# A change to a kernel

A Trainium2 kernel in Tile for eight cores. Each change is traced through the code before it is run; then its result is given, and at the end why.

## The inputs

From the reference program:

~~~python
kernel_name = 'mk_macaron_d1_jaxref_r4_5dcc6d'
~~~

The reference program's inputs, by name, type and shape, before any split over the cores:

~~~text
L0_attn_x: bfloat16 [2, 2048, 256]
L0_attn_Wq: bfloat16 [256, 256]
L0_attn_bq: bfloat16 [256]
L0_attn_Wk: bfloat16 [256, 256]
L0_attn_bk: bfloat16 [256]
L0_attn_Wv: bfloat16 [256, 256]
L0_attn_bv: bfloat16 [256]
L0_attn_Wo: bfloat16 [256, 256]
L0_attn_bo: bfloat16 [256]
L0_ffn_router_w: bfloat16 [4, 256]
L0_ffn_rn_g: bfloat16 [256]
L0_ffn_rn_b: bfloat16 [256]
L0_ffn_w1: bfloat16 [4, 256, 512]
L0_ffn_ln_g: bfloat16 [4, 512]
L0_ffn_ln_b: bfloat16 [4, 512]
L0_ffn_w2: bfloat16 [4, 512, 256]
L0_ffn_on_g: bfloat16 [256]
L0_ffn_on_b: bfloat16 [256]
~~~

## The kernel

This version passes the check below.

~~~python
import numpy as np
import ml_dtypes
from contextlib import ExitStack
import concourse.bass as bass
import concourse.tile as tile
from concourse import mybir
from concourse.libnrt import TRN2_NUM_CORES_PER_NODE, PhysicalAddress, get_dma_mask_from_physical, logical_to_physical_core_id
BF = mybir.dt.bfloat16
F32 = mybir.dt.float32
AF = mybir.ActivationFunctionType
ALU = mybir.AluOpType
AX = mybir.AxisListType
P = 128
D = 256
E = 4
HF = 512
NT = 4
EPS = 1e-5
def input_shard_spec():
    return {"L0_attn_x": ("core_a", ("core_b", "hbm"), None)}
N_ENG = 8
def _route(logical, node):
    phys = logical_to_physical_core_id(logical, node, trn_type="TRN2")
    rank = logical % 8
    root = logical_to_physical_core_id(logical - rank, node, trn_type="TRN2")
    legal = get_dma_mask_from_physical(phys, root)
    eng = [e for e in range(16) if legal >> e & 1][:N_ENG]
    assert len(eng) == N_ENG, (len(eng), phys, root)
    pa = PhysicalAddress.from_phys(root)
    return phys, (rank, pa.rid, pa.pnc, sum(1 << e for e in eng))
def _routes():
    tables = [dict(_route(lg, node) for lg in range(TRN2_NUM_CORES_PER_NODE)) for node in range(2)]
    same = tables[0] == tables[1]
    n = TRN2_NUM_CORES_PER_NODE * (1 if same else 2)
    def pick(arm):
        return tables[0 if same else arm.node_id_4 & 1][arm.pa.phys]
    return n, pick
def _consts():
    ident = np.eye(P)
    causal = (np.arange(P)[:, None] <= np.arange(P)[None, :]).astype(np.float64)
    blk = (np.arange(P)[:, None] // 16 == np.arange(P)[None, :] // 16).astype(np.float64)
    e0 = np.zeros((P, P))
    e0[0, :] = 1.0
    rt = (np.arange(P)[:, None] % 16 == np.arange(16)[None, :]).astype(np.float64)
    c = np.concatenate([ident, causal, blk, e0, rt], axis=1)
    return c.astype(ml_dtypes.bfloat16)
def _prefix_tables():
    out = np.zeros((8, P, P))
    for me in range(8):
        for r in range(8):
            if r // 4 == me // 4 and r < me:
                for n in range(16):
                    out[me, r * 16 + n, n::16] = 1.0
    return out.astype(ml_dtypes.bfloat16)
def kernel(tc, ins, outs):
    nc = tc.nc
    out = outs[0]
    x_d = ins["L0_attn_x"]
    consts_d = nc.inline_tensor(_consts(), name="consts")
    pref_d = nc.inline_tensor(_prefix_tables(), name="prefix")
    nc.scalar.preload_act_table_set("natural_log_exp_and_others")
    with ExitStack() as ctx:
        cp = ctx.enter_context(tc.tile_pool(name="cp", bufs=1))
        wk = ctx.enter_context(tc.tile_pool(name="wk", bufs=2))
        ps = ctx.enter_context(tc.tile_pool(name="ps", bufs=1, space=bass.MemoryType.PSUM))
        def bank(tag):
            return ps.tile([P, 512], F32, tag=tag, name=tag, bufs={"m": 4, "o": 2, "y": 2}[tag])
        def tbank(tag):
            return bank(tag)[:].bitcast(BF)
        pinned = [False]
        def mm(*args, **kw):
            i = nc.tensor.matmul(*args, **kw)
            if pinned[0]:
                tc.keep_in_program_order(i)
        def tr(*args, **kw):
            i = nc.tensor.transpose(*args, **kw)
            if pinned[0]:
                tc.keep_in_program_order(i)
        xb = cp.tile([P, NT, D], BF, name="xb")
        nc.sync.dma_start(out=xb[:], in_=x_d[0].rearrange("(t p) d -> p t d", p=P))
        cst = cp.tile([P, 4 * P + 16], BF, name="cst")
        nc.scalar.dma_start(out=cst[:], in_=consts_d[:, :])
        ident, causal, blk, e0 = (cst[:, i * P:(i + 1) * P] for i in range(4))
        rt = cst[:, 512:528]
        prm = cp.tile([16, P], BF, name="prm")
        nc.scalar.dma_start(out=prm[0:8], in_=ins["L0_ffn_router_w"].rearrange("e (k p) -> (e k) p", p=P))
        bt = cp.tile([P, HF], BF, name="bt")
        nc.scalar.dma_start(out=bt[:].rearrange("(e q) h -> e q h", q=32)[:, 0], in_=ins["L0_ffn_ln_b"][:, :])
        w1 = cp.tile([P, E, 2, HF], BF, name="w1")
        gb = cp.tile([P, E, HF], BF, name="gb")
        for e in range(E):
            nc.sync.dma_start(out=w1[:, e], in_=ins["L0_ffn_w1"][e].rearrange("(k p) h -> p k h", p=P))
            nc.sync.dma_start(out=gb[:, e], in_=ins["L0_ffn_ln_g"][e].partition_broadcast(P))
        nc.gpsimd.dma_start(out=prm[8:10], in_=ins["L0_ffn_rn_g"].rearrange("(k p) -> k p", p=P))
        nc.gpsimd.dma_start(out=prm[10:12], in_=ins["L0_ffn_rn_b"].rearrange("(k p) -> k p", p=P))
        nc.gpsimd.dma_start(out=prm[12:14], in_=ins["L0_attn_bq"].rearrange("(k p) -> k p", p=P))
        nc.gpsimd.dma_start(out=prm[14:16], in_=ins["L0_attn_bk"].rearrange("(k p) -> k p", p=P))
        w2 = cp.tile([P, E, 4, D], BF, name="w2")
        nc.sync.dma_start(out=w2[:].rearrange("p e c d -> p (e c) d"), in_=ins["L0_ffn_w2"].rearrange("e (c p) d -> p (e c) d", p=P))
        ong = cp.tile([P, D], BF, name="ong")
        onb = cp.tile([P, D], BF, name="onb")
        bob = cp.tile([P, D], BF, name="bob")
        nc.sync.dma_start(out=ong[:], in_=ins["L0_ffn_on_g"][:].partition_broadcast(P))
        nc.sync.dma_start(out=onb[:], in_=ins["L0_ffn_on_b"][:].partition_broadcast(P))
        nc.sync.dma_start(out=bob[:], in_=ins["L0_attn_bo"][:].partition_broadcast(P))
        wat = cp.tile([P, 4, 2, D], BF, name="wat")
        for i, n in enumerate(("Wk", "Wv", "Wq", "Wo")):
            nc.sync.dma_start(out=wat[:, i], in_=ins["L0_attn_" + n].rearrange("(o p) d -> p o d", p=P))
        kvb = cp.tile([P, 512], BF, name="kvb")
        nc.sync.dma_start(out=kvb[:, 0:256], in_=ins["L0_attn_bk"][:].partition_broadcast(P))
        nc.sync.dma_start(out=kvb[:, 256:512], in_=ins["L0_attn_bv"][:].partition_broadcast(P))
        pid = nc.sync.partition_id()
        rw = cp.tile([P, P], BF, name="rw")
        nc.sync.dma_start(out=rw[:], in_=pref_d[bass.ds(pid, 1), :, :].rearrange("o p f -> (o p) f"))
        zero = cp.tile([P, 512], BF, name="zero")
        nc.vector.memset(zero[:], 0.0)
        eps_t = cp.tile([P, 1], F32, name="eps_t")
        nc.vector.memset(eps_t[:], EPS)
        ones = cp.tile([P, 1], BF, name="ones")
        nc.vector.memset(ones[:], 1.0)
        rneg = cp.tile([P, E, P], BF, name="rneg")
        amat = cp.tile([P, E, P], BF, name="amat")
        nc.vector.memset(rneg[:], 0.0)
        for e in range(E):
            nc.vector.memset(rneg[32 * e:32 * e + 1, e], -1.0)
        stdt = cp.tile([P, 4, 2, P], BF, name="stdt")
        nc.vector.memset(stdt[:].rearrange("p a j q -> p (a j q)"), 0.0)
        onef = cp.tile([P, P], F32, name="onef")
        nc.vector.memset(onef[:], 1.0 / D)
        thr = cp.tile([P, 4, 4], F32, name="thr")
        nc.gpsimd.memset(thr[:], 0.0)
        for i in range(1, 4):
            nc.gpsimd.memset(thr[:, i, 0:i], 1e-37)
        def rsqrt(dst, src, scale=1.0):
            n = src.shape[-1]
            ln = wk.tile([P, n], F32, tag="ln%d" % n, name="ln", bufs=3)
            nc.scalar.activation(out=ln[:], in_=src, func=AF.Ln, bias=eps_t[:], scale=scale)
            nc.scalar.activation(out=dst, in_=ln[:], func=AF.Exp, scale=-0.5)
        def ln_a(src, hf):
            ts = [2 * hf, 2 * hf + 1]
            st = wk.tile([P, 2, 6], F32, tag="st", name="st")
            mv = wk.tile([P, 2, 2], F32, tag="mv", name="mv")
            r1 = wk.tile([P, 2], F32, tag="r1", name="r1")
            for j, t in enumerate(ts):
                nc.vector.bn_stats(out=st[:, j], in_=src[:, t])
                nc.vector.bn_aggr(out=mv[:, j], in_=st[:, j])
            rsqrt(r1[:], mv[:, :, 1])
            h = wk.tile([P, 2, D], BF, tag="h", name="h")
            for j, t in enumerate(ts):
                nc.vector.tensor_scalar(out=h[:, j], in0=src[:, t], scalar1=mv[:, j, 0:1], scalar2=r1[:, j:j + 1], op0=ALU.subtract, op1=ALU.mult)
            return h, mv, r1
        def ln_b(h, n=0):
            hT = wk.tile([P, 2, 256], BF, tag="hT", name="hT")
            tb = bank("m")
            warm(tb, n)
            tp = tb[:].bitcast(BF)
            for j in range(2):
                for k in range(2):
                    tr(tp[:, k * 256 + j * P:k * 256 + (j + 1) * P], h[:, j, k * P:(k + 1) * P], ident)
            nc.scalar.copy(out=hT[:].rearrange("p a b -> p (a b)"), in_=tp[:, 0:512])
            return hT
        def ln_ratio(mv, r1):
            u = wk.tile([P, 2], F32, tag="u", name="u")
            ratio = wk.tile([P, 2], F32, tag="ratio", name="ratio")
            nc.vector.tensor_tensor(out=u[:], in0=mv[:, :, 1], in1=r1[:], op=ALU.mult)
            nc.vector.tensor_tensor(out=u[:], in0=u[:], in1=r1[:], op=ALU.mult)
            rsqrt(ratio[:], u[:])
            return ratio
        def gather(cc, i, ts, x3, allx, outv):
            sl = slice(ts[0], ts[-1] + 1)
            n_arms, arms = _routes()
            for arm in tc.SwitchCoreId([mybir.EngineType.Pool, mybir.EngineType.SP], n=n_arms):
                rank, rid, pnc, mask = arms(arm)
                if rank == 0:
                    cc.wait_entry_barrier(synchronizes=[allx[:, :, sl]])
                    nc.sync.dma_start(out=outv[:, 0, sl], in_=x3[:, sl])
                    cc.wait_inc(cc.sems[i], 7 * N_ENG, acquire=[allx[:, 1:8, sl]])
                    for t in ts:
                        nc.sync.dma_start(out=outv[:, 1:8, t], in_=allx[:, 1:8, t])
                else:
                    cc.remote_dma(allx[:, rank, sl], x3[:, sl], remote_sem=cc.sems[i], pid=pnc, routing_id=rid, dma_engine_mask=mask)
        def warm(b, n):
            for i in range(n):
                mm(b[:], lhsT=zero[:, 0:P], rhs=zero[:], start=True, stop=True)
        for i in range(7):
            warm(bank("m"), 1)
        wc = cp.tile([P, E, 2, HF], BF, name="wc")
        w1g = cp.tile([P, E, 2, HF], BF, name="w1g")
        mneg = cp.tile([P, E, 2], F32, name="mneg")
        def prep_w(e):
            for k in range(2):
                wp = bank("m")
                if k == 0:
                    mm(wp[:], lhsT=amat[:, e], rhs=w1[:, e, 0], start=True, stop=True)
                else:
                    mm(wp[:], lhsT=rneg[:, e], rhs=w1[:, e, 0], start=True, stop=False)
                    mm(wp[:], lhsT=ident, rhs=w1[:, e, 1], start=False, stop=True)
                uc = wk.tile([P, HF], BF, tag="uc", name="uc", bufs=4)
                nc.scalar.activation(out=uc[:], in_=wp[:], func=AF.Copy, scale=-1.0 / HF, accum_out=mneg[:, e, k:k + 1])
                if e == 0:
                    nc.vector.scalar_tensor_tensor(out=w1g[:, e, k], in0=wp[:], scalar=mneg[:, e, k:k + 1], in1=gb[:, e], op0=ALU.add, op1=ALU.mult)
                nc.gpsimd.tensor_scalar(out=wc[:, e, k], in0=uc[:], scalar1=-float(HF), scalar2=mneg[:, e, k:k + 1], op0=ALU.mult, op1=ALU.add)
                if e:
                    nc.vector.tensor_tensor(out=w1g[:, e, k], in0=wc[:, e, k], in1=gb[:, e], op=ALU.mult)
            row = slice(32 * e, 32 * e + 1)
            nc.gpsimd.tensor_copy(out=w1g[row, e, 0], in_=bt[row])
        def spread(hT, eng):
            hx = wk.tile([P, E, 256], BF, tag="hx", name="hx")
            eng.tensor_copy(out=hx[:], in_=hT[:, 0:1].to_broadcast([P, E, 256]))
            return hx
        xT = cp.tile([P, 2, 512], BF, name="xT")
        xtp = tbank("m")
        for t in range(NT):
            for k in range(2):
                tr(xtp[:, k * 512 + t * P:k * 512 + (t + 1) * P], xb[:, t, k * P:(k + 1) * P], ident)
        h0 = ln_a(xb, 0)
        nc.scalar.copy(out=xT[:].rearrange("p a b -> p (a b)"), in_=xtp[:, 0:1024])
        hT0 = ln_b(h0[0])
        nc.vector.tensor_tensor(out=amat[:], in0=rneg[:], in1=ident.unsqueeze(1).to_broadcast([P, E, P]), op=ALU.add)
        prep_w(0)
        par = cp.tile([P, 2], F32, name="par")
        h1 = ln_a(xb, 1)
        hT1 = ln_b(h1[0])
        hx0 = spread(hT0, nc.vector)
        nc.vector.tensor_reduce(out=par[:], in_=blk.rearrange("p (g j f) -> p j g f", j=2, f=16), axis=AX.XY, op=ALU.max)
        prf = cp.tile([P, 16], F32, name="prf")
        prb = cp.tile([P, 12], BF, name="prb")
        wrf = prf[:, 0:8].rearrange("p (e k) -> p k e", k=2)
        wrb = prb[:, 0:8].rearrange("p (e k) -> p k e", k=2)
        rnb = prb[:, 10:12]
        bqkf = prf[:, 12:16].rearrange("p (a k) -> p a k", k=2)
        wg = cp.tile([P, 2, E], F32, name="wg")
        cb = cp.tile([P, 8], F32, name="cb")
        wgc = cp.tile([P, 2, E], F32, name="wgc")
        whl = cp.tile([P, 2, 2, E], BF, name="whl")
        bkp = cp.tile([P, 2], F32, name="bkp")
        ong5 = cp.tile([P, D], F32, name="ong5")
        onb5 = cp.tile([P, D], F32, name="onb5")
        def params(i):
            if i == 0:
                prt = tbank("m")
                tr(prt[:, 0:16], prm[:], ident[0:16, 0:16])
                nc.vector.tensor_copy(out=prf[:], in_=prt[:, 0:16])
                nc.vector.tensor_copy(out=prb[:], in_=prf[:, 0:12])
                for k in range(2):
                    nc.vector.tensor_scalar(out=wg[:, k], in0=wrf[:, k], scalar1=prf[:, 8 + k:9 + k], scalar2=None, op0=ALU.mult)
                nc.vector.tensor_scalar(out=bkp[:], in0=bqkf[:, 1], scalar1=par[:, 1:2], scalar2=None, op0=ALU.mult)
            if i == 1:
                cb_ps = bank("m")
                for k in range(2):
                    mm(cb_ps[:, 0:4], lhsT=rnb[:, k:k + 1].to_broadcast([P, P]), rhs=wrb[:, k], start=(k == 0), stop=(k == 1))
                for k in range(2):
                    mm(cb_ps[:, 4:8], lhsT=onef[:], rhs=wg[:, k], start=(k == 0), stop=(k == 1))
                nc.vector.tensor_copy(out=cb[:], in_=cb_ps[:, 0:8])
                nc.vector.tensor_tensor(out=wgc[:], in0=wg[:], in1=cb[:, 4:8].unsqueeze(1).to_broadcast([P, 2, E]), op=ALU.subtract)
                nc.vector.tensor_copy(out=whl[:, 0], in_=wgc[:])
                nc.vector.tensor_tensor(out=whl[:, 1], in0=wgc[:], in1=whl[:, 0], op=ALU.subtract)
        ln1 = [(hT0, hx0, lambda: ln_ratio(h0[1], h0[2]), h0[2]), (hT1, None, lambda: ln_ratio(h1[1], h1[2]), h1[2])]
        params(0)
        prep_w(1)
        params(1)
        x0b = cp.tile([P, NT, D], F32, name="x0b")
        def base1():
            nc.gpsimd.tensor_scalar(out=ong5[:], in0=ong[:], scalar1=0.5, scalar2=0.0, op0=ALU.mult, op1=ALU.add)
            nc.gpsimd.tensor_scalar(out=onb5[:], in0=onb[:], scalar1=0.5, scalar2=0.0, op0=ALU.mult, op1=ALU.add)
            for t in range(NT):
                nc.gpsimd.tensor_tensor(out=x0b[:, t], in0=xb[:, t], in1=onb5[:], op=ALU.add)
        def ffn(get_ln, src_b5, done, first, flush=None, hooks=[]):
            hx, aas, gts, lns, accs, grs, vps = {}, {}, {}, {}, {}, {}, {}
            hss, obs = [], {}
            def var(hf, e, js, tag="m"):
                if hf not in vps:
                    vps[hf] = wk.tile([P, 2, E, 2], F32, tag="var", name="var")
                raw = first and hf == 0
                for j in js:
                    vp = bank(tag)
                    on_act = j == 1 and (e < 2 or not raw)
                    wv = w1 if raw and not on_act else wc
                    for k in range(2):
                        mm(vp[:], lhsT=lns[hf][0][:, k, j * P:(j + 1) * P], rhs=wv[:, e, k], start=(k == 0), stop=(k == 1))
                    if on_act:
                        sq = wk.tile([P, HF], BF, tag="sq", name="sq")
                        nc.scalar.activation(out=sq[:], in_=vp[:], func=AF.Square, scale=HF ** -0.5, accum_out=vps[hf][:, j, e, 1:2])
                    else:
                        sv = wk.tile([P, 6], F32, tag="sv", name="sv", bufs=4)
                        nc.vector.bn_stats(out=sv[:], in_=vp[:])
                        nc.vector.bn_aggr(out=vps[hf][:, j, e], in_=sv[:])
            def std_a(hf):
                ph = hf if first else 2 + hf
                ln = wk.tile([P, 8], F32, tag="lns", name="lns")
                nc.scalar.activation(out=ln[:], in_=vps[hf][:, :, :, 1].rearrange("p j e -> p (j e)"), func=AF.Ln, bias=eps_t[:], scale=1.0)
                if hf == 0:
                    nc.scalar.activation(out=stdt[:, ph].rearrange("p j (e q) -> p j e q", q=32)[:, :, :, 0], in_=ln[:].rearrange("p (j e) -> p j e", j=2), func=AF.Exp, scale=0.5)
                gr = wk.tile([P, 2, E], F32, tag="gr", name="gr")
                nc.scalar.activation(out=gr[:].rearrange("p j e -> p (j e)"), in_=ln[:], func=AF.Exp, scale=-0.5)
                grs[hf] = gr
            def std_b(hf):
                ph = hf if first else 2 + hf
                sb = bank("m")
                if ph == 2:
                    warm(sb, 3)
                sp = sb[:].bitcast(BF)
                for j in range(2):
                    tr(sp[:, j * P:(j + 1) * P], stdt[:, ph, j], ident)
                for e in range(E):
                    row = slice(32 * e, 32 * e + 1)
                    dst = hss[0][row, e, 0] if hf else hx[0][row, e]
                    if e % 2:
                        nc.vector.tensor_copy(out=dst, in_=sp[row, 0:256])
                    else:
                        nc.scalar.copy(out=dst, in_=sp[row, 0:256])
            def prescale():
                hT = lns[1][0]
                sc = wk.tile([P, 2, E], BF, tag="sc", name="sc")
                nc.vector.tensor_tensor(out=sc[:], in0=grs[1][:], in1=gts[1][:], op=ALU.mult)
                hs = wk.tile([P, E, 2, 256], BF, tag="hs", name="hs")
                hss.append(hs)
                for p in range(2):
                    sp = bank("m")
                    for i in range(2):
                        for j in range(2):
                            mm(sp[:, (i * 2 + j) * P:(i * 2 + j + 1) * P], lhsT=sc[:, j, 2 * p + i:2 * p + i + 1].to_broadcast([P, P]), rhs=ident, start=True, stop=True)
                    sx = wk.tile([P, 2, 256], BF, tag="sx", name="sx")
                    nc.scalar.copy(out=sx[:].rearrange("p a f -> p (a f)"), in_=sp[:])
                    for i in range(2):
                        nc.vector.tensor_tensor(out=hs[:, 2 * p + i], in0=hT[:], in1=sx[:, i:i + 1].to_broadcast([P, 2, 256]), op=ALU.mult)
            def scales(hf):
                nc.vector.tensor_tensor(out=grs[hf][:], in0=grs[hf][:], in1=gts[hf][:], op=ALU.mult)
            def w1_part(u):
                hf, e = divmod(u, 4)
                hT = lns[hf][0]
                a = wk.tile([P, 4, 256], BF, tag="a", name="a", bufs=4)
                aas[u] = a
                for b in range(2):
                    hid = bank("m")
                    if not first and u == 0 and b == 0:
                        warm(hid, 2)
                    for cc in range(2):
                        c = 2 * b + cc
                        mm(hid[:, cc * 256:(cc + 1) * 256], lhsT=w1g[:, e, 1, c * P:(c + 1) * P], rhs=hss[0][:, e, 1] if hf else hT[:, 1], start=True, stop=False)
                        mm(hid[:, cc * 256:(cc + 1) * 256], lhsT=w1g[:, e, 0, c * P:(c + 1) * P], rhs=hss[0][:, e, 0] if hf else hx[0][:, e], start=False, stop=True)
                    dst = a[:, 2 * b:2 * b + 2].rearrange("p c f -> p (c f)")
                    if b == 0 or u in (0, 4, 5, 6, 7):
                        nc.scalar.activation(out=dst, in_=hid[:], func=AF.Relu)
                    else:
                        nc.vector.tensor_scalar(out=dst, in0=hid[:], scalar1=0.0, scalar2=None, op0=ALU.max)
            def router(hf):
                hT, _, get_ratio, r1 = lns[hf]
                ratio = get_ratio()
                lgp = bank("y")
                for j in range(2):
                    n = 0
                    for k in range(2):
                        lhs = xT[:, k, (2 * hf + j) * P:(2 * hf + j + 1) * P] if first else hT[:, k, j * P:(j + 1) * P]
                        for s in range(2):
                            mm(lgp[:, j * 4:(j + 1) * 4], lhsT=lhs, rhs=whl[:, s, k], start=(n == 0), stop=(n == 3))
                            n += 1
                if first:
                    rr = wk.tile([P, 2], F32, tag="rr", name="rr")
                    nc.vector.tensor_tensor(out=rr[:], in0=ratio[:], in1=r1[:], op=ALU.mult)
                else:
                    rr = ratio
                lg = wk.tile([P, 2, E], F32, tag="lg", name="lg")
                nc.vector.tensor_tensor(out=lg[:], in0=lgp[:, 0:8].rearrange("p (t e) -> p t e", e=4), in1=rr[:].unsqueeze(2).to_broadcast([P, 2, E]), op=ALU.mult)
                nc.vector.tensor_tensor(out=lg[:], in0=lg[:], in1=cb[:, 0:4].unsqueeze(1).to_broadcast([P, 2, E]), op=ALU.add)
                mx = wk.tile([P, 2], F32, tag="mx", name="mx")
                nc.vector.tensor_reduce(out=mx[:], in_=lg[:], axis=AX.X, op=ALU.max)
                nc.vector.tensor_tensor(out=lg[:], in0=lg[:], in1=mx[:].unsqueeze(2).to_broadcast([P, 2, E]), op=ALU.subtract)
                ex = wk.tile([P, 2, E], F32, tag="ex", name="ex")
                nc.scalar.activation(out=ex[:], in_=lg[:], func=AF.Exp)
                df = wk.tile([P, 2, 4, 4], F32, tag="df", name="df")
                for j in range(2):
                    nc.vector.tensor_tensor(out=df[:, j], in0=lg[:, j].unsqueeze(2).to_broadcast([P, 4, 4]), in1=lg[:, j].unsqueeze(1).to_broadcast([P, 4, 4]), op=ALU.subtract)
                nc.vector.tensor_tensor(out=df[:], in0=df[:], in1=thr[:].unsqueeze(1).to_broadcast([P, 2, 4, 4]), op=ALU.is_ge)
                wins = wk.tile([P, 2, E], F32, tag="wins", name="wins")
                nc.vector.tensor_reduce(out=wins[:], in_=df[:], axis=AX.X, op=ALU.add)
                zs = wk.tile([P, 2], F32, tag="zs", name="zs")
                nc.vector.tensor_reduce(out=zs[:], in_=ex[:], axis=AX.X, op=ALU.add)
                gt = wk.tile([P, 2, E], F32, tag="gt", name="gt")
                nc.vector.scalar_tensor_tensor(out=gt[:], in0=wins[:], scalar=2.5, in1=ex[:], op0=ALU.is_ge, op1=ALU.mult)
                s2 = wk.tile([P, 2], F32, tag="s2", name="s2")
                nc.vector.tensor_reduce(out=s2[:], in_=gt[:], axis=AX.X, op=ALU.add)
                nc.vector.scalar_tensor_tensor(out=s2[:], in0=zs[:], scalar=1e-8, in1=s2[:], op0=ALU.mult, op1=ALU.add)
                nc.vector.reciprocal(out=s2[:], in_=s2[:])
                nc.vector.tensor_tensor(out=gt[:], in0=gt[:], in1=s2[:].unsqueeze(2).to_broadcast([P, 2, E]), op=ALU.mult)
                gts[hf] = gt
                if hf:
                    nc.vector.tensor_copy(out=stdt[:, hf if first else 2 + hf].rearrange("p j (e q) -> p j e q", q=32)[:, :, :, 0], in_=gt[:])
            def w2_sum(u, j):
                e, a = u - 4, aas[u]
                if e == 0:
                    obs[j] = bank("o")
                for c in range(4):
                    mm(obs[j][:, 0:256], lhsT=a[:, c, j * P:(j + 1) * P], rhs=w2[:, e, c], start=(e == 0 and c == 0), stop=(e == 3 and c == 3))
            def out_ln(j):
                st = wk.tile([P, 6], F32, tag="sto", name="sto")
                mv = wk.tile([P, 2], F32, tag="mvo", name="mvo")
                r1 = wk.tile([P, 1], F32, tag="r1p", name="r1p")
                acc = wk.tile([P, D], F32, tag="acco", name="acco")
                nc.vector.bn_stats(out=st[:], in_=obs[j][:, 0:256])
                nc.vector.bn_aggr(out=mv[:], in_=st[:])
                rsqrt(r1[:], mv[:, 1:2])
                nc.vector.scalar_tensor_tensor(out=acc[:], in0=obs[j][:, 0:256], scalar=mv[:, 0:1], in1=ong5[:], op0=ALU.subtract, op1=ALU.mult)
                done(2 + j, acc[:], r1[:], src_b5)
            def w2_part(u):
                hf, e = divmod(u, 4)
                if e == 0:
                    accs[hf] = wk.tile([P, 2, D], F32, tag="acc", name="acc")
                acc, gt, a = accs[hf], grs[hf], aas[u]
                ob = bank("o")
                os_ = [ob[:, 0:256], ob[:, 256:512]]
                for j in range(2):
                    for c in range(4):
                        mm(os_[j], lhsT=a[:, c, j * P:(j + 1) * P], rhs=w2[:, e, c], start=(c == 0), stop=(c == 3))
                for j in range(2):
                    if e == 0:
                        nc.scalar.activation(out=acc[:, j], in_=os_[j], func=AF.Copy, scale=gt[:, j, e:e + 1])
                    elif e < 3:
                        tmp = wk.tile([P, D], F32, tag="tmp", name="tmp", bufs=4)
                        nc.scalar.activation(out=tmp[:], in_=os_[j], func=AF.Copy, scale=gt[:, j, e:e + 1])
                        nc.gpsimd.tensor_tensor(out=acc[:, j], in0=tmp[:], in1=acc[:, j], op=ALU.add)
                    else:
                        nc.vector.scalar_tensor_tensor(out=acc[:, j], in0=os_[j], scalar=gt[:, j, e:e + 1], in1=acc[:, j], op0=ALU.mult, op1=ALU.add)
                if e == 3:
                    st = wk.tile([P, 2, 6], F32, tag="st", name="st")
                    mv = wk.tile([P, 2, 2], F32, tag="mv", name="mv")
                    r1 = wk.tile([P, 2], F32, tag="r1o", name="r1o")
                    for j in range(2):
                        nc.vector.bn_stats(out=st[:, j], in_=acc[:, j])
                        nc.vector.bn_aggr(out=mv[:, j], in_=st[:, j])
                    rsqrt(r1[:], mv[:, :, 1])
                    for j in range(2):
                        nc.vector.scalar_tensor_tensor(out=acc[:, j], in0=acc[:, j], scalar=mv[:, j, 0:1], in1=ong5[:], op0=ALU.subtract, op1=ALU.mult)
                        done(j, acc[:, j], r1[:, j:j + 1], src_b5)
                    flush([0, 1])
            pinned[0] = False
            lns[0] = get_ln(0)
            if first:
                lns[1] = get_ln(1)
                for e in range(E):
                    var(0, e, [0], "oy"[e % 2])
                hx[0] = lns[0][1]
                for e in (2, 3, 0, 1):
                    var(0, e, [1], "oy"[e % 2])
                std_a(0)
                std_b(0)
                prep_w(2)
                router(0)
                scales(0)
                prep_w(3)
            else:
                hx[0] = lns[0][1]
                for e in range(E):
                    var(0, e, [0, 1])
                lns[1] = get_ln(1)
                std_a(0)
                std_b(0)
                router(0)
                scales(0)
            pinned[0] = True
            w1_part(0)
            var(1, 0, [0, 1])
            w1_part(1)
            var(1, 1, [0, 1])
            w2_part(0)
            router(1)
            var(1, 2, [0, 1])
            w1_part(2)
            w2_part(1)
            if first:
                base1()
            var(1, 3, [0, 1])
            std_a(1)
            w1_part(3)
            w2_part(2)
            prescale()
            for f in hooks:
                f()
            w2_part(3)
            std_b(1)
            w1_part(4)
            for u in (4, 5):
                w1_part(u + 1)
                w2_sum(u, 0)
                w2_sum(u, 1)
            w1_part(7)
            for j in range(2):
                w2_sum(6, j)
                w2_sum(7, j)
                out_ln(j)
                if not first:
                    flush([2 + j])
            if first:
                flush([2, 3])
        x1 = cp.tile([P, NT, D], F32, name="x1")
        x1o = cp.tile([P, NT, D], F32, name="x1o")
        def done1(t, acc, r1, b5):
            if r1 is None:
                nc.gpsimd.tensor_tensor(out=x1[:, t], in0=acc, in1=b5[:, t], op=ALU.add)
            else:
                nc.vector.scalar_tensor_tensor(out=x1[:, t], in0=acc, scalar=r1, in1=b5[:, t], op0=ALU.mult, op1=ALU.add)
        ve = cp.tile([P, NT, 2, 8, 2, 16], BF, name="ve")
        nc.gpsimd.memset(ve[:], 0.0)
        wt = cp.tile([P, 2, 4, D], BF, name="wt")
        def attn_weights():
            for ic in range(2):
                tp = tbank("m")
                for i in range(4):
                    for oc in range(2):
                        tr(tp[:, (i * 2 + oc) * P:(i * 2 + oc + 1) * P], wat[:, i, oc, ic * P:(ic + 1) * P], ident)
                nc.scalar.copy(out=wt[:, ic].rearrange("p i d -> p (i d)"), in_=tp[:, 0:1024])
        kv = cp.tile([P, NT, 512], BF, name="kv")
        qT = cp.tile([P, 2, 512], BF, name="qT")
        kT = cp.tile([P, 2, 2, 512], BF, name="kT")
        pfx = cp.tile([P, NT + 1, 2, P], BF, name="pfx")
        mine = cp.tile([16, D], BF, name="mine")
        every = cp.tile([P, D], BF, name="every")
        yT = cp.tile([P, 2, 512], BF, name="yT")
        mp = cp.tile([P, 2, D], BF, name="mp")
        pfxT = cp.tile([P, 2, 2, P], BF, name="pfxT")
        blk2 = blk.unsqueeze(1).to_broadcast([P, 2, P])
        hTs = {}
        lna = {}
        def attn_lna(ts):
            hf = ts[0] // 2
            lna[hf] = ln_a(x1, hf)[0]
        def attn_lnb(hf):
            hTs[hf] = ln_b(lna[hf], 2 * hf)
        def attn_kv(hf):
            hT = hTs[hf]
            for j in range(2):
                t = 2 * hf + j
                pt = bank("m")
                if hf and not j:
                    warm(pt, 2)
                for k in range(2):
                    mm(pt[:], lhsT=hT[:, k, j * P:(j + 1) * P], rhs=wt[:, k, 0:2].rearrange("p i d -> p (i d)"), start=(k == 0), stop=(hf == 1 and k == 1))
                if hf == 0:
                    mm(pt[:], lhsT=e0, rhs=kvb[:], start=False, stop=True)
                    nc.scalar.copy(out=kv[:, t], in_=pt[:])
                else:
                    nc.vector.tensor_tensor(out=kv[:, t], in0=pt[:], in1=kvb[:], op=ALU.add)
                vv = kv[:, t, 256:512].rearrange("p (g j f) -> p g j f", j=2, f=16)
                for jj in range(2):
                    nc.gpsimd.tensor_copy(out=ve[:, t, jj, :, jj], in_=vv[:, :, jj])
        def attn_send_a():
            sp = bank("m")
            for c in range(2):
                for t in range(NT):
                    mm(sp[:, c * P:(c + 1) * P], lhsT=kv[:, t, 256 + c * P:256 + (c + 1) * P], rhs=kv[:, t, c * P:(c + 1) * P], start=(t == 0), stop=(t == NT - 1))
            nc.vector.tensor_tensor(out=pfxT[:, 1], in0=sp[:, 0:256].rearrange("p (c f) -> p c f", c=2), in1=blk2, op=ALU.mult)
        def attn_send_b():
            cps = bank("m")
            mm(cps[0:16, 0:256], lhsT=rt, rhs=pfxT[:, 1].rearrange("p c f -> p (c f)"), start=True, stop=True)
            nc.vector.tensor_copy(out=mine[:], in_=cps[0:16, 0:256])
            inc = cc.remote_dma_broadcast_einops(every[:], mine[:], remote_sem=recv, repeat="R p f -> S (R p) f")
            cc.wait_inc(recv, inc, acquire=[every[:]])
        def attn_qk(hf):
            hT = hTs[hf]
            tok = slice(hf * 256, (hf + 1) * 256)
            pqk = [bank("m"), bank("m")]
            for c in range(2):
                for i, w in ((0, 0), (1, 2)):
                    for k in range(2):
                        mm(pqk[c][:, i * 256:(i + 1) * 256], lhsT=wt[:, k, w, c * P:(c + 1) * P], rhs=hT[:, k], start=(k == 0), stop=(k == 1))
            def on_act(c):
                nc.scalar.activation(out=kT[:, c, 1, tok], in_=pqk[c][:, 0:256], func=AF.Identity, bias=bkp[:, c:c + 1], scale=par[:, 1:2])
            def on_dve(c):
                nc.vector.tensor_scalar(out=kT[:, c, 0, tok], in0=pqk[c][:, 0:256], scalar1=bqkf[:, 1, c:c + 1], scalar2=par[:, 0:1], op0=ALU.add, op1=ALU.mult)
            on_act(0)
            nc.scalar.activation(out=qT[:, 0, tok], in_=pqk[0][:, 256:512], func=AF.Identity, bias=bqkf[:, 0, 0:1], scale=1.0)
            on_dve(1)
            on_dve(0)
            on_act(1)
            nc.scalar.activation(out=qT[:, 1, tok], in_=pqk[1][:, 256:512], func=AF.Identity, bias=bqkf[:, 0, 1:2], scale=1.0)
        def attn_state(hf):
            for n in ((1, 2) if hf == 0 else (3,)):
                sp = bank("m")
                for c in range(2):
                    for t in range(n):
                        mm(sp[:, c * P:(c + 1) * P], lhsT=kv[:, t, c * P:(c + 1) * P], rhs=kv[:, t, 256 + c * P:256 + (c + 1) * P], start=(t == 0), stop=(t == n - 1))
                nc.vector.tensor_tensor(out=pfx[:, n], in0=sp[:, 0:256].rearrange("p (c f) -> p c f", c=2), in1=blk2, op=ALU.mult)
        ams = {}
        def attn_scores(t):
            tok = slice(t * P, (t + 1) * P)
            scs = [bank("m" if g < 2 else "oy"[t % 2]) for g in range(4)]
            warm(scs[0], (4, 1, 2, 1)[t])
            for c in range(2):
                for j in range(2):
                    for g in range(4):
                        rows = slice(g * 32, (g + 1) * 32)
                        mm(scs[g][:, (c * 2 + j) * P:(c * 2 + j + 1) * P], lhsT=kT[rows, c, j, tok], rhs=qT[rows, c, tok], start=True, stop=True)
            for g in (2, 0, 3, 1):
                am = wk.tile([P, 4, P], BF, tag="am%d" % g, name="am")
                ams[t, g] = am
                if g < 2:
                    nc.vector.tensor_tensor(out=am[:], in0=scs[g][:].rearrange("p (a f) -> p a f", a=4), in1=causal.unsqueeze(1).to_broadcast([P, 4, P]), op=ALU.mult)
                else:
                    nc.scalar.copy(out=am[:].rearrange("p a f -> p (a f)"), in_=scs[g][:])
                    nc.gpsimd.affine_select(out=am[:], in_=am[:], pattern=[[0, 4], [1, P]], compare_op=ALU.is_ge, fill=0.0, base=0, channel_multiplier=-1)
        def attn_y(t):
            tok = slice(t * P, (t + 1) * P)
            yp = bank("y")
            warm(yp, 1)
            if t:
                for c in range(2):
                    mm(yp[:, c * P:(c + 1) * P], lhsT=pfx[:, t, c], rhs=qT[:, c, tok], start=(c == 0), stop=False, skip_group_check=True)
            for c in range(2):
                for j in range(2):
                    for g in range(4):
                        rows = slice(g * 32, (g + 1) * 32)
                        mm(yp[rows, c * P:(c + 1) * P], lhsT=ve[:, t, j, c * 4 + g].rearrange("p j f -> p (j f)"), rhs=ams[t, g][:, c * 2 + j], start=(t == 0 and c == 0 and j == 0), stop=(c == 1 and j == 1), skip_group_check=True)
            nc.scalar.copy(out=yT[:, :, tok], in_=yp[:, 0:256].rearrange("p (c f) -> p c f", c=2))
        def attn_out(hf):
            pt = bank("y")
            for j in range(2):
                t = 2 * hf + j
                sl = slice(j * D, (j + 1) * D)
                for c in range(2):
                    mm(pt[:, sl], lhsT=yT[:, c, t * P:(t + 1) * P], rhs=wt[:, c, 3], start=(c == 0), stop=False)
                mm(pt[:, sl], lhsT=e0, rhs=bob[:], start=False, stop=True)
            ts = slice(2 * hf, 2 * hf + 2)
            nc.vector.tensor_tensor(out=x1o[:, ts].rearrange("p t d -> p (t d)"), in0=pt[:], in1=x1[:, ts].rearrange("p t d -> p (t d)"), op=ALU.add)
        with tc.collective(replica_groups=[list(range(8))], shared_outs=[every[:]], sems=1) as cc:
            (recv,) = cc.sems
            ffn(lambda hf: ln1[hf], x0b, done1, True, attn_lna, [attn_weights])
            attn_lnb(0)
            attn_kv(0)
            attn_qk(0)
            with tc.high_priority():
                attn_lnb(1)
                attn_kv(1)
            attn_qk(1)
            with tc.high_priority():
                attn_send_a()
            attn_scores(0)
            with tc.high_priority():
                attn_send_b()
            attn_scores(1)
            attn_state(0)
            attn_y(0)
            attn_y(1)
        attn_scores(2)
        attn_state(1)
        attn_scores(3)
        attn_out(0)
        attn_y(2)
        attn_y(3)
        x2 = cp.tile([P, NT, D], F32, name="x2")
        x2b = cp.tile([P, NT, D], F32, name="x2b")
        gps = bank("m")
        warm(gps, 2)
        mm(gps[:, 0:256], lhsT=rw[:], rhs=every[:], start=True, stop=True)
        nc.vector.tensor_tensor(out=pfxT[:, 0], in0=gps[:, 0:256].rearrange("p (c f) -> p c f", c=2), in1=blk2, op=ALU.mult)
        attn_out(1)
        mps = [bank("o"), bank("o")]
        warm(mps[0], 2)
        for c in range(2):
            mm(mps[c][:, 0:D], lhsT=pfxT[:, 0, c], rhs=wt[:, c, 3], start=True, stop=True)
        nc.scalar.copy(out=mp[:, 0], in_=mps[0][:, 0:D])
        nc.vector.tensor_copy(out=mp[:, 1], in_=mps[1][:, 0:D])
        lnx = {}
        for hf in range(2):
            for j in range(2):
                pt = bank("m")
                t = 2 * hf + j
                for c in range(2):
                    mm(pt[:, j * D:(j + 1) * D], lhsT=qT[:, c, t * P:(t + 1) * P], rhs=mp[:, c], start=(c == 0), stop=(c == 1))
                nc.vector.tensor_tensor(out=x2[:, t], in0=pt[:, j * D:(j + 1) * D], in1=x1o[:, t], op=ALU.add)
            lnx[hf] = ln_a(x2, hf)
        def ln2(hf):
            h, mv, r1 = lnx[hf]
            hT = ln_b(h, 0 if hf else 6)
            return hT, None if hf else spread(hT, nc.vector), lambda: ln_ratio(mv, r1), r1
        def base2():
            for t in range(NT):
                nc.gpsimd.tensor_tensor(out=x2b[:, t], in0=x2[:, t], in1=onb5[:], op=ALU.add)
        x3 = cp.tile([P, NT, D], BF, name="x3")
        def done2(t, acc, r1, b5):
            if r1 is None:
                nc.gpsimd.tensor_tensor(out=x3[:, t], in0=acc, in1=b5[:, t], op=ALU.add)
            else:
                nc.vector.scalar_tensor_tensor(out=x3[:, t], in0=acc, scalar=r1, in1=b5[:, t], op0=ALU.mult, op1=ALU.add)
        allx = cp.tile([P, 8, NT, D], BF, name="allx")
        outv = out.rearrange("b s d -> (b s) d").rearrange("(r t p) d -> p r t d", p=P, t=NT)
        with tc.collective(replica_groups=[list(range(8))], shared_outs=[allx[:]], sems=3) as cc:
            ffn(ln2, x2b, done2, False, lambda ts: gather(cc, max(0, ts[0] - 1), ts, x3, allx, outv), [base2])
~~~

## The check

Each version is built for the chip and then run in the instruction-level simulator with its race detector on. The run must end, and the outputs must be finite and agree with the reference within bounds. A version can fail by a data race, a semaphore race, a deadlock, NaN or inf, wrong values, a read of memory that it has not written, or a refusal by the build. The simulator fills memory that was never written with NaN and refuses most reads of bytes that still belong to an earlier tile. Tile gives a tile its slot at its first write; tiles of one tag take their slots in the order in which the code first writes them, while other ready work may be reordered; a deadlock over slots is found when the kernel is built.

## Change 1, to the kernel above

~~~diff
--- before.py
+++ after.py
@@ -204,6 +204,25 @@
                     nc.vector.tensor_tensor(out=w1g[:, e, k], in0=wc[:, e, k], in1=gb[:, e], op=ALU.mult)
             row = slice(32 * e, 32 * e + 1)
             nc.gpsimd.tensor_copy(out=w1g[row, e, 0], in_=bt[row])
+        gram = cp.tile([P, E, 3, P], BF, name="gram")
+        wcts = {}
+        def gram_t(e):
+            wct = wk.tile([P, 4, 2, P], BF, tag="wct", name="wct", bufs=2)
+            wcts[e] = wct
+            tp = tbank("m")
+            for c in range(4):
+                for k in range(2):
+                    tr(tp[:, (c * 2 + k) * P:(c * 2 + k + 1) * P], wc[:, e, k, c * P:(c + 1) * P], ident)
+            nc.scalar.copy(out=wct[:].rearrange("p c k f -> p (c k f)"), in_=tp[:, 0:1024])
+        def gram_g(e):
+            wct = wcts[e]
+            ga = bank("m")
+            for c in range(4):
+                mm(ga[:, 0:256], lhsT=wct[:, c, 1], rhs=wct[:, c].rearrange("p k f -> p (k f)"), start=(c == 0), stop=(c == 3))
+            for c in range(4):
+                mm(ga[:, 256:384], lhsT=wct[:, c, 0], rhs=wct[:, c, 0], start=(c == 0), stop=(c == 3))
+            nc.scalar.copy(out=gram[:, e, 1:3].rearrange("p a f -> p (a f)"), in_=ga[:, 128:384])
+            nc.scalar.activation(out=gram[:, e, 0], in_=ga[:, 0:128], func=AF.Copy, scale=2.0)
         def spread(hT, eng):
             hx = wk.tile([P, E, 256], BF, tag="hx", name="hx")
             eng.tensor_copy(out=hx[:], in_=hT[:, 0:1].to_broadcast([P, E, 256]))
@@ -285,10 +304,31 @@
                         sv = wk.tile([P, 6], F32, tag="sv", name="sv", bufs=4)
                         nc.vector.bn_stats(out=sv[:], in_=vp[:])
                         nc.vector.bn_aggr(out=vps[hf][:, j, e], in_=sv[:])
+            tts = {}
+            def quad_u(hf, e):
+                hT = lns[hf][0]
+                up = bank("m")
+                if hf == 0:
+                    warm(up, 3 if e == 0 else 1)
+                mm(up[:, 0:256], lhsT=gram[:, e, 2], rhs=hT[:, 0], start=True, stop=False)
+                mm(up[:, 0:256], lhsT=gram[:, e, 0], rhs=hT[:, 1], start=False, stop=True)
+                mm(up[:, 256:512], lhsT=gram[:, e, 1], rhs=hT[:, 1], start=True, stop=True)
+                tts[hf, e] = wk.tile([P, 2, 256], BF, tag="tt", name="tt", bufs=4)
+                src = up
+                if hf == 1 or e % 2:
+                    src = wk.tile([P, 512], BF, tag="uq", name="uq")
+                    nc.scalar.copy(out=src[:], in_=up[:])
+                nc.vector.tensor_tensor(out=tts[hf, e][:].rearrange("p k f -> p (k f)"), in0=src[:], in1=hT[:].rearrange("p k f -> p (k f)"), op=ALU.mult)
+            def quad_o(hf, e):
+                if hf not in vps:
+                    vps[hf] = bank("y" if hf else "o")
+                for j in range(2):
+                    for k in range(2):
+                        mm(vps[hf][:, j * 4 + e:j * 4 + e + 1], lhsT=tts[hf, e][:, k, j * P:(j + 1) * P], rhs=ones[:], start=(k == 0), stop=(k == 1))
             def std_a(hf):
                 ph = hf if first else 2 + hf
                 ln = wk.tile([P, 8], F32, tag="lns", name="lns")
-                nc.scalar.activation(out=ln[:], in_=vps[hf][:, :, :, 1].rearrange("p j e -> p (j e)"), func=AF.Ln, bias=eps_t[:], scale=1.0)
+                nc.scalar.activation(out=ln[:], in_=vps[hf][:, :, :, 1].rearrange("p j e -> p (j e)") if first else vps[hf][:, 0:8], func=AF.Ln, bias=eps_t[:], scale=1.0 if first else 1.0 / HF)
                 if hf == 0:
                     nc.scalar.activation(out=stdt[:, ph].rearrange("p j (e q) -> p j e q", q=32)[:, :, :, 0], in_=ln[:].rearrange("p (j e) -> p j e", j=2), func=AF.Exp, scale=0.5)
                 gr = wk.tile([P, 2, E], F32, tag="gr", name="gr")
@@ -340,7 +380,7 @@
                         mm(hid[:, cc * 256:(cc + 1) * 256], lhsT=w1g[:, e, 1, c * P:(c + 1) * P], rhs=hss[0][:, e, 1] if hf else hT[:, 1], start=True, stop=False)
                         mm(hid[:, cc * 256:(cc + 1) * 256], lhsT=w1g[:, e, 0, c * P:(c + 1) * P], rhs=hss[0][:, e, 0] if hf else hx[0][:, e], start=False, stop=True)
                     dst = a[:, 2 * b:2 * b + 2].rearrange("p c f -> p (c f)")
-                    if b == 0 or u in (0, 4, 5, 6, 7):
+                    if b == 0 or u in (4, 5, 6, 7) or u == 0 and not first:
                         nc.scalar.activation(out=dst, in_=hid[:], func=AF.Relu)
                     else:
                         nc.vector.tensor_scalar(out=dst, in0=hid[:], scalar1=0.0, scalar2=None, op0=ALU.max)
@@ -444,38 +484,54 @@
                     var(0, e, [1], "oy"[e % 2])
                 std_a(0)
                 std_b(0)
-                prep_w(2)
                 router(0)
                 scales(0)
-                prep_w(3)
             else:
                 hx[0] = lns[0][1]
                 for e in range(E):
-                    var(0, e, [0, 1])
+                    quad_u(0, e)
+                    quad_o(0, e)
                 lns[1] = get_ln(1)
                 std_a(0)
                 std_b(0)
                 router(0)
                 scales(0)
             pinned[0] = True
-            w1_part(0)
-            var(1, 0, [0, 1])
-            w1_part(1)
-            var(1, 1, [0, 1])
-            w2_part(0)
-            router(1)
-            var(1, 2, [0, 1])
-            w1_part(2)
-            w2_part(1)
             if first:
+                w1_part(0)
+                prep_w(2)
+                var(1, 0, [0, 1])
+                w1_part(1)
+                prep_w(3)
+                w2_part(0)
+                var(1, 1, [0, 1])
+                router(1)
+                var(1, 2, [0, 1])
+                w1_part(2)
+                w2_part(1)
                 base1()
-            var(1, 3, [0, 1])
+                var(1, 3, [0, 1])
+            else:
+                w1_part(0)
+                quad_u(1, 0)
+                quad_u(1, 1)
+                w1_part(1)
+                quad_u(1, 2)
+                w2_part(0)
+                quad_o(1, 0)
+                quad_o(1, 1)
+                quad_u(1, 3)
+                router(1)
+                w1_part(2)
+                w2_part(1)
+                quad_o(1, 2)
+                quad_o(1, 3)
+                for f in hooks:
+                    f()
             std_a(1)
             w1_part(3)
             w2_part(2)
             prescale()
-            for f in hooks:
-                f()
             w2_part(3)
             std_b(1)
             w1_part(4)
@@ -483,6 +539,9 @@
                 w1_part(u + 1)
                 w2_sum(u, 0)
                 w2_sum(u, 1)
+                if u == 4 and first:
+                    for f in hooks:
+                        f()
             w1_part(7)
             for j in range(2):
                 w2_sum(6, j)
@@ -531,8 +590,6 @@
             for j in range(2):
                 t = 2 * hf + j
                 pt = bank("m")
-                if hf and not j:
-                    warm(pt, 2)
                 for k in range(2):
                     mm(pt[:], lhsT=hT[:, k, j * P:(j + 1) * P], rhs=wt[:, k, 0:2].rearrange("p i d -> p (i d)"), start=(k == 0), stop=(hf == 1 and k == 1))
                 if hf == 0:
@@ -584,7 +641,6 @@
         def attn_scores(t):
             tok = slice(t * P, (t + 1) * P)
             scs = [bank("m" if g < 2 else "oy"[t % 2]) for g in range(4)]
-            warm(scs[0], (4, 1, 2, 1)[t])
             for c in range(2):
                 for j in range(2):
                     for g in range(4):
@@ -627,34 +683,41 @@
             attn_lnb(0)
             attn_kv(0)
             attn_qk(0)
+            gram_t(0)
             with tc.high_priority():
                 attn_lnb(1)
                 attn_kv(1)
             attn_qk(1)
             with tc.high_priority():
                 attn_send_a()
+            gram_g(0)
             attn_scores(0)
             with tc.high_priority():
                 attn_send_b()
+            gram_t(1)
             attn_scores(1)
             attn_state(0)
+            gram_g(1)
+            gram_t(2)
             attn_y(0)
+            attn_scores(2)
             attn_y(1)
-        attn_scores(2)
+        gram_g(2)
+        gram_t(3)
         attn_state(1)
         attn_scores(3)
         attn_out(0)
+        gram_g(3)
         attn_y(2)
         attn_y(3)
         x2 = cp.tile([P, NT, D], F32, name="x2")
         x2b = cp.tile([P, NT, D], F32, name="x2b")
         gps = bank("m")
-        warm(gps, 2)
         mm(gps[:, 0:256], lhsT=rw[:], rhs=every[:], start=True, stop=True)
         nc.vector.tensor_tensor(out=pfxT[:, 0], in0=gps[:, 0:256].rearrange("p (c f) -> p c f", c=2), in1=blk2, op=ALU.mult)
         attn_out(1)
         mps = [bank("o"), bank("o")]
-        warm(mps[0], 2)
+        warm(mps[0], 1)
         for c in range(2):
             mm(mps[c][:, 0:D], lhsT=pfxT[:, 0, c], rhs=wt[:, c, 3], start=True, stop=True)
         nc.scalar.copy(out=mp[:, 0], in_=mps[0][:, 0:D])
~~~

### Trace

1. Hunks in order.
 - New `gram` (cp, [P,4,3,128] BF). `gram_t` reads `wc` and writes `wct` (tag bufs=2) through a full "m" bank; `gram_g` writes `gram` from one "m" bank.
 - New `quad_u` ("m" bank, `tt` bufs=4, `uq` bufs=2) and `quad_o` (`vps` becomes an "o" or "y" bank). `std_a` reads columns 0:8 of it with scale 1/HF when not `first`.
 - ReLU of u=0, b=1 goes to VectorE in the first FFN.
 - `prep_w(2)` and `prep_w(3)` move behind `w1_part(0)` and `w1_part(1)`. The second FFN uses the quad calls. Hooks move.
 - Several `warm` calls are removed or shortened. `attn_scores(2)` moves ahead of `attn_y(1)`.

2. Does the Gram algebra hold? `wct[:, c, k]` holds hidden units c*128.. on partitions and input rows of half k on columns. In `gram_g`, `lhsT=wct[:, c, 1]`, rhs both halves: `ga[:,0:128]`=G10, `ga[:,128:256]`=G11, then `ga[:,256:384]`=G00. The copy of 128:384 gives slot 1=G11 and slot 2=G00; slot 0=2·G10. In `quad_u`, columns 0:256 are G00·h0 plus (2·G10)ᵀ·h1 = 2·G01·h1, and columns 256:512 are G11·h1. Multiplying by `hT` and summing both halves gives h0G00h0 + 2h0G01h1 + h1G11h1, the full form. `std_a` multiplies by 1/512 and adds eps. The values match a variance, provided `wc` is centred over hidden units, which `prep_w` does with `mneg`.

3. Row 32e of `wc[:, e, 0]`: `amat` subtracts row 32e from every row, so that row is zero. `quad_u` takes `lns[hf][0]`, not `hx` whose row 32e is overwritten by `std_b`. The sum of h is zero, so subtracting a common row changes nothing mathematically.

4. Does bf16 break it? Subtracting a common row puts about |w_r|² in each G entry. Rounding by up to 2^-8 of roughly 512σ² gives an error of up to about two σ² per entry. Over 256×256 random-sign terms this is a few hundred σ² against about 512·256σ²=131072σ², a few tenths of a percent at most. Rounding in `tt` averages over 256 terms. The final Ln argument stays firmly positive. Small against a variance; closed as to size, the exact bound being unprinted.

5. PSUM groups. In `ga` the first group runs c=0..3 and stops before the second starts; the second start clears bits but, as the Trainium skill's PSUM page states, not data. `up`: group 0:256 closes before 256:512 opens. `quad_o`: column j*4+e, k=0 starts and k=1 stops; first (j=0,e=0) column 0, then column 4, last column 7. All eight columns are written before `[:, 0:8]` is read. No two groups are open in one bank, provided matmuls of one tile keep their queue order: for hf=0 they are unpinned, but they write one tile's bank, where TensorE pairs retain queue order under the bank tracking.

6. Could `quad_o` operands be illegal? lhsT is `tt` [128,128] BF, rhs `ones` [128,1] BF, output one fp32 column. `ones` is memset early. VectorE in `quad_u` takes one PSUM or `uq` input plus SBUF `hT`: at most one PSUM input. `gram_t` writes 8·128=1024 BF=2048 B, exactly one bank, in even runs, each 128 wide.

7. Who writes before each read? `gram_t(e)` reads `wc[:, e]` from `prep_w(0..3)`, all inside the first `ffn`. `gram_g(3)` precedes the second `ffn`. In the first FFN `var(0,2..3,...)` uses raw `w1` with `bn_stats` (on_act false for e≥2), so the late `prep_w(2)` is not needed; `var(0,0..1,[1])` needs `wc` of 0 and 1, made earlier. `prep_w(2)` stands before `var(1,2)` and `w1_part(2)`; `prep_w(3)` before `var(1,3)` and `w1_part(3)`.

8. Moved hooks. `attn_weights` writes `wt` after u=4's `w2_sum`; first reader is `attn_kv(0)`, after `ffn`. `base2` fills `x2b` before `std_a(1)`; its reader is `done2`, reached in `w2_part(3)`. Both precede their readers.

9. Deadlock over "y" and "o" in FFN 2? "o": the two `mps` are copied into `mp`, then `vps[0]`, then `w2_part(0)`; `vps[0]` ends at `std_a(0)`, issued before any pinned "o" user. "y": `attn_out(1)`, lgp of `router(0)`, `vps[1]`, lgp of `router(1)`. `vps[1]` takes the slot of `attn_out(1)`'s bank and stays until `std_a(1)`; lgp of `router(1)` takes the other slot, freed by `router(0)`'s read. No third "y" tile comes before `std_a(1)`. It closes with exactly two slots.

10. "m" and small tags. `tt`: four from hf=0 are each read by `quad_o(0,e)` in the same trip; (1,0)..(1,3) reuse those four. `uq` is copied and used at once. `wct`: t0,g0,t1,g1,t2,g2,t3,g3, so one is live at a time. Each "m" bank of `gram_t`, `gram_g`, `quad_u` and `prep_w` is drained by an ACT, VectorE or both consumer that does not depend on later PE work. `uc` has four slots, drained by GpSimd.

11. `attn_scores(2)` before `attn_y(1)`: `am` tags have two slots, t=0 and t=1 occupy them, and t=2 needs t=0's, read last in `attn_y(0)`, which stands ahead. `attn_scores(3)` needs t=1's, released by `attn_y(1)`, also ahead. Scores(2) take two "o" banks, freed by scores(0)'s ACT copies; `attn_y(1)` takes "y". Had it stood before `attn_y(0)`, pinned order would have cycled; it does not.

12. It now lies inside the collective, with `affine_select` on GpSimd behind `cc.wait_inc(recv, ...)`. That wait needs the peers' sends, which precede scores(2) in their code, so no cross-core cycle. The increment and wait lines are untouched.

13. Removed warms only wrote zeros which a following `start=True` overwrote or which nothing reads. In scores, each row tile g still has its own bank, so the row-tile collision rule of the Trainium skill's PSUM page is respected. `attn_y` keeps its warm and flags.

14. Space: gram 3072, wct 4096, tt 4096, uq 2048 = 13312 B. The large constants add to about 120 KiB and `wk` to about 52 KiB, so near 185 KiB against 208 KiB usable. PSUM tags stay 4+2+2=8.

15. ReLU condition: `b == 0 or u in (4, 5, 6, 7) or u == 0 and not first` always sends each half to one engine, both computing max(x,0).

16. Weighing: no fault was found certain on any schedule. The riskiest new accesses are `vps[1]` held in "y" across `router(1)`, closed by the second "y" slot and by `std_a(1)` releasing it, and the bf16 variance, estimated well below a percent. The forecast is a pass.

Verdict before the run: it passes the check (chance of passing: 86 in 100).

### Result

The version passed the check.

## Why change 1 passed

A near version read memory that it had not written, or went out of bounds:

~~~text
concourse.bass_interp.WorkerFailure: Worker process crashed during simulation: 1 (exit code 1), 2 (exit code 1), 3 (exit code 1), 4 (exit code 1), 5 (exit code 1), 6 (exit code 1), 7 (exit code 1), 8 (exit code 1)
Worker 1 raised RuntimeError: Attempt to read data for sbuf tensor x2b_1246 (id: 187) accessed memory that's uninitialized
(The other workers' errors are in this exception's `raised`, and on stderr.)
~~~

From that version to this one:

~~~diff
--- before.py
+++ after.py
@@ -527,4 +527,6 @@
                 quad_o(1, 2)
                 quad_o(1, 3)
+                for f in hooks:
+                    f()
             std_a(1)
             w1_part(3)
@@ -538,5 +540,5 @@
                 w2_sum(u, 0)
                 w2_sum(u, 1)
-                if u == 4:
+                if u == 4 and first:
                     for f in hooks:
                         f()
~~~

The place most easily broken is the writer of `x2b`. `base2` is its only writer: `nc.gpsimd.tensor_tensor(out=x2b[:, t], in0=x2[:, t], ...)`. It runs only where the loop `for f in hooks: f()` stands in the second `ffn`. The first reader is `done2`, which takes `b5[:, t]` for t=0 and 1 when `w2_part(3)` reaches `if e == 3:`.

In the near version the only hook loop stood under `if u == 4:`, after `w2_part(3)`. So `done2` read `x2b` before any write in program order, and Tile had no earlier write to make the read wait for. The message names that buffer: "sbuf tensor x2b_1246 ... uninitialized".

This version runs the hooks in the non-`first` branch, directly after `quad_o(1, 3)` and before `std_a(1)`, so all four slices of `x2b` are written before `w2_part(3)`. `if u == 4 and first:` keeps the late place for `attn_weights` alone, whose `wt` is first read in `attn_kv(0)`, after that `ffn`.

The rule, write before first read in program order, comes from the check's text and the message. That `done2` at t=0 is the failing read is likely; the message names only the buffer. Neither version was run on a chip.

The trace in hindsight. The forecast was right. Step 8 decided it: it names `base2`, `x2b` and the reader `done2` in `w2_part(3)`, in the right order, though the closing step ranks `vps[1]` and the bf16 variance as riskier.

Step 12 is false in "`affine_select` on GpSimd behind `cc.wait_inc(recv, ...)`": by default that call executes nothing and holds no engine. Later accesses of `every`, first the `gps` matmul, wait for the count. Its conclusion of no cycle stands.

Step 7 is false in "all inside the first `ffn`": `prep_w(0)` and `prep_w(1)` are called before `ffn`, and only `prep_w(2)` and `prep_w(3)` inside it. Its conclusion stands, since all four calls precede `gram_t(0)` in the code.

Step 11's aside that scores(2) ahead of `attn_y(0)` "would have cycled" does not follow from the code. The scores matmuls wait for PSUM banks and their inputs but not for `am`, and only the later writes of `am` wait for `attn_y(0)`. With scores(2) directly before `attn_y(0)`, TensorE could still reach `attn_y(0)` and free those slots.

Step 4's error size is an estimate; the pass settles that the result stays within the check's bounds. For the printed order, the pass also settles steps 9 to 11: no slot deadlock was found. Recounts of the 13312 B, the two "y" slots and the Gram slots agree.

To carry over. When a change moves a callback that fills a buffer, find the first reader of that buffer in every call of the shared function, and check that the new place precedes it in each call, not only in the one the move was meant for.
